# A change to a kernel

A Trainium2 kernel in raw Bass. Each change is traced through the code before it is run; then its result is given, and at the end why.

## The inputs

The reference program's inputs, by name, type and shape:

~~~text
x: float32 [4096, 512]
adj: int32 [4096, 4096]
L0_gnn_Wq: float32 [512, 512]
L0_gnn_bq: float32 [512]
L0_gnn_Wk: float32 [512, 512]
L0_gnn_bk: float32 [512]
L0_gnn_Wv: float32 [512, 512]
L0_gnn_bv: float32 [512]
L0_gnn_Wo: float32 [512, 512]
L0_gnn_bo: float32 [512]
L0_gnn_W1: float32 [2048, 512]
L0_gnn_b1: float32 [2048]
L0_gnn_W2: float32 [512, 2048]
L0_gnn_b2: float32 [512]
L0_gnn_ln1_g: float32 [512]
L0_gnn_ln1_b: float32 [512]
L0_gnn_ln2_g: float32 [512]
L0_gnn_ln2_b: float32 [512]
~~~

## The kernel

This version passes the check below. Parts that the changes do not touch are left out, as marked.

~~~python
import numpy as np
import concourse.bass as bass
from concourse import mybir
from contextlib import ExitStack
F32 = mybir.dt.float32
F32R = mybir.dt.float32r
BF16 = mybir.dt.bfloat16
F16 = mybir.dt.float16
I32 = mybir.dt.int32
U32 = mybir.dt.uint32
U8 = mybir.dt.uint8
ALU = mybir.AluOpType
# ... lines 13 to 15 left out
N = 4096
D = 512
# ... lines 18 to 22 left out
CD = D // P
CF = F // P
QT = 64
T = N // QT
HP = H // 2
VW = 2 * DK + 1
KVW = D + HP * VW
G = 512
NG = N // G
TG = G // P
TQ = G // QT
BYTES = QT // 8
WORDS = BYTES // 4
KVX = KVW + T * WORDS
# ... lines 37 to 46 left out
NB = 6
ROUNDS = (T * (N // KEYS) + NB - 1) // NB
IMAX = (ROUNDS + 2) * NB
B = N // P
CELL = B
# ... lines 52 to 65 left out
def project_and_list(nc, a, q_tab, kv_tab, cell_tab, rec_tab, it_tile, it_reset, it_last, rounds, early, zero):
    with ExitStack() as ctx:
# ... lines 68 to 70 left out
        with ExitStack() as loaded:
            raw = lambda name, cols: loaded.enter_context(nc.sbuf_tensor(f"qkv_{name}", [P, CD, cols], F32))
            w = [raw(f"w_{n}", D) for n in "qkv"]
            x = [raw(f"x_{b}", G) for b in range(2)]
        w_low = [sb(f"w_low_{n}", [P, CD, D], F32R) for n in "qkv"]
        x_low = [sb(f"x_low_{b}", [P, CD, G], F32R) for b in range(2)]
        w_high = [sb(f"w_high_{n}", [P, CD, D], F32R) for n in "qkv"]
        x_high = [sb(f"x_high_{b}", [P, CD, G], F32R) for b in range(2)]
        bq = sb("bq", [P, CD])
# ... lines 80 to 82 left out
        q = [sb(f"q_{b}", [P, TQ, HP, QT]) for b in range(2)]
        kv = [sb(f"kv_{b}", [P, TG, KVW]) for b in range(2)]
        flag = [sb(f"flag_{b}", [P, B, QT], U8) for b in range(2)]
        either = sb("either", [P, TQ, B], I32)
        red = sb("red", [P, TQ, B])
        found = sb("found", [P, TQ, B])
        ADJ = 4
        adj = sb("adj", [P, ADJ, B, QT], I32)
        bits = sb("bits", [P, B, T, WORDS], I32)
        own = sb("own", [P, T])
        own_half = sb("own_half", [P, T, 2])
        below = sb("below", [P, P])
        ident = sb("ident", [P, P])
        dump = sb("dump", [P, T])
        zeros = sb("zeros", [P, 1])
        weight = sb("weight", [P, B])
        cell = sb("cell", [P, T])
        iota_item = sb("iota_item", [P, IMAX])
        ones = sb("ones", [P, P])
        minus = sb("minus", [T, P])
        word = sb("word", [P, T, 2])
        cnt = sb("cnt", [P, T])
        gi = sb("gi", [P, T], I32)
        gf = sb("gf", [P, T])
        cum = sb("cum", [P, T])
        place = sb("place", [P, TQ])
        filled = sb("filled", [P, TQ])
        index = sb("index", [P, T], I32)
        end = sb("end", [T, 1])
        blk = sb("blk", [P, BLOCKS])
        need = sb("need", [P, 2])
        blocks = sb("blocks", [P, 1], I32)
        room = adj[:, :, :, :].rearrange("p n b q -> p (n b q)").bitcast(F32)
        part = lambda n, cols: room[:, n * WIDE:n * WIDE + cols]
        cells = room[:, 0:2 * WIDE].rearrange("p (w k) -> p w k", k=2)
        low = [part(2 + n, WIDE) for n in range(2)]
        top = [part(4 + n, WIDE) for n in range(2)]
        since = [part(6 + n, WIDE) for n in range(2)]
        z = [part(8 + n, W) for n in range(8)]
        past = room[0:T - 1, 8 * WIDE:8 * WIDE + 1 + IMAX]
        diag = room[0:T, 9 * WIDE + IMAX:9 * WIDE + IMAX + T]
        rnd = room[:, 9 * WIDE + IMAX + T:9 * WIDE + IMAX + T + IMAX // NB]
        rec = room[:, 16 * WIDE:16 * WIDE + REC * W // CK].bitcast(I32).rearrange("p (w r) -> p w r", r=REC)
        q_ps = ps("q_ps", [P, 2, G])
        kv_ps = ps("kv_ps", [P, 4, D])
        l_ps = ps("l_ps", [P, 2, BANK])
        w_in = [sem(f"w_in_{n}") for n in "qkv"]
        b_in, c_in = sem("b_in"), sem("c_in")
        early_in, zero_set = sem("early_in"), sem("zero_set")
        x_in = [sem(f"x_in_{b}") for b in range(2)]
        q_out = [sem(f"q_out_{b}") for b in range(2)]
        kv_out = [sem(f"kv_out_{b}") for b in range(2)]
        zeroed = sem("zeroed")
        zeros_out, zeros_set = sem("zeros_out"), sem("zeros_set")
        q_sum, q_done = sem("q_sum"), sem("q_done")
        kv_sum, kv_done = sem("kv_sum"), sem("kv_done")
        bias_done = sem("bias_done")
        w_high_done, w_low_done = sem("w_high_done"), sem("w_low_done")
        x_high_done, x_low_done = sem("x_high_done"), sem("x_low_done")
        adj_in = [sem(f"adj_in_{b}") for b in range(ADJ)]
        own_in = sem("own_in")
        own_done, flag_done = sem("own_done"), sem("flag_done")
        pairs_done, fours_done, bits_done = (sem(f"{name}_done") for name in ("pairs", "fours", "bits"))
        bits_out = sem("bits_out")
        cnt_done = sem("cnt_done")
        base_done = sem("base_done")
        placed = sem("placed")
        scattered = sem("scattered")
        past_done, tile_sum, tile_read = sem("past_done"), sem("tile_sum"), sem("tile_read")
        counted = sem("counted")
        cells_free, cells_in = sem("cells_free"), sem("cells_in")
        rec_done, rec_out = sem("rec_done"), sem("rec_out")
        chain = sem("chain")
        passed = sem("passed")
        block = ctx.enter_context(nc.Block())
        CONSTS = ("own", "below", "ident", "dump", "weight", "cell", "iota_item")
# ... lines 159 to 168 stand in the diff
        @block.sync
        def _(sp):
            for n, name in enumerate(("wqT", "wkT", "wvT")):
                sp.dma_start(w[n][:, :, :], a[name].rearrange("(c p) o -> p c o", p=P)).then_inc(w_in[n], 16)
            for t in range(T):
                if t >= ADJ:
                    wait_alone(sp, passed, (flag_done, t - ADJ + 1))
                sp.dma_start(adj[:, t % ADJ, :, :], a["adj_tab"][t * N:(t + 1) * N, :].rearrange("(p b) q -> p b q", b=B))\
                    .then_inc(adj_in[t % ADJ], 16)
                if t == ADJ - 1:
                    sp.wait_ge(zeroed, 1)
                    for n in range(4):
# ... lines 181 to 206 stand in the diff
            sp.wait_ge(bits_out, 16)
        @block.gpsimd
        def _(pool):
            pool.dma_start(own_half[:, :, :], a["own_half"].rearrange("p (t h) -> p t h", h=2)).then_inc(own_in, 16)
            pool.dma_start(bq[:, :], a["bq"]).then_inc(b_in, 16)
            for row in (0, 32):
                pool.dma_start(bk[row:row + 1, :], a["bk"].rearrange("(a o) -> a o", a=1)).then_inc(b_in, 16)
            pool.memset(q[1][:, :, :, :], 0.0).then_inc(zeroed, 1)
            for b in range(2):
                for c in range(HP):
                    at = D + c * VW + DK
                    pool.memset(kv[b][:, :, at:at + 1], 1.0).then_inc(zeroed, 1)
            pool.wait_ge(zeros_out, 16 * 4)
            def scatter(n):
                wait_alone(pool, passed, (placed, n + 1))
                for t in range(n * TQ, (n + 1) * TQ):
                    pool.indirect_dma_start(out=cell_tab, out_offset=bass.IndirectOffsetOnAxis(ap=index[:, t:t + 1].bitcast(U32), axis=0),
                                            in_=word[:, t, :], in_offset=None).then_inc(scattered, 16)
            for n in range(NG):
                scatter(n)
            pool.wait_ge(scattered, 16 * T)
        @block.tensor
        def _(pe):
            PASSES = ((0, 0), (1, 0), (0, 1))
            weight_part = lambda n, k: (w_high[n][:, :, :], w_low[n][:, :, :])[k]
            row_part = lambda b, k: (x_high[b][:, :, :], x_low[b][:, :, :])[k]
            TERMS = [(i, l, k) for l, k in PASSES for i in range(CD)]
            def sums(n):
                pe.wait_ge(cnt_done, n + 1)
                tiles = slice(n * TQ, (n + 1) * TQ)
                at = n * 2 * TQ
                pe.matmul(l_ps[:, 0, at:at + TQ], below[:, :], cnt[:, tiles], start=True, stop=True)
                pe.matmul(l_ps[:, 0, at + TQ:at + 2 * TQ], ones[:, :], cnt[:, tiles], start=True, stop=True).then_inc(base_done, 1)
            def items(n):
                (lo, hi), step = TILES[n // 2], n % 2
                pe.wait_ge(past_done, 1)
                if n >= 2:
                    pe.wait_ge(tile_read, n - 1)
                out = l_ps[:, 1 - step, 0:hi - lo]
                mm = pe.matmul(out, ones[0:T - 1, :], past[:, 1 + lo:1 + hi], start=True, stop=not step)
                if step:
                    mm = pe.matmul(out, minus[0:T - 1, :], past[:, lo:hi], start=False, stop=True)
                mm.then_inc(tile_sum, 1)
            def chunk(n):
                if n in SUMS:
                    sums(SUMS[n])
                if n in PAST:
                    items(PAST[n])
            def group(g):
# ... lines 256 to 258 left out
                for c in range(CD):
# ... lines 260 to 263 left out
                    if g or c >= 2:
                        pe.wait_ge(q_done, g * CD + c - 1)
# ... lines 266 to 274 left out
                for t in range(TG):
                    for n in range(2):
                        at = 2 * t + n
                        chunk(g * CHUNKS + CD + at)
# ... lines 279 to 282 left out
                        if at >= 4 or g:
                            pe.wait_ge(kv_done, g * 2 * TG + at - 3)
                        for i, l, k in TERMS:
                            mm = pe.matmul(kv_ps[:, at % 4, :], row_part(b, l)[:, i, t * P:(t + 1) * P], weight_part(1 + n, k)[:, i, :],
                                           start=(i, l, k) == TERMS[0], stop=n == 1 and (i, l, k) == TERMS[-1])
                        if n == 0:
                            mm = pe.matmul(kv_ps[:, at % 4, :], pick[:, :], bk_parts[:, :], start=False, stop=True)
                        mm.then_inc(kv_sum, 1)
            for g in range(NG):
                group(g)
        @block.scalar
        def _(act):
            def load(g):
                act.dma_start(x[g % 2][:, :, :], a["xT"][:, g * G:(g + 1) * G].rearrange("(c p) n -> p c n", p=P))\
                    .then_inc(x_in[g % 2], 16)
            load(0)
            load(1)
            for dst, name in zip((own, below, ident, dump, weight, cell, iota_item), CONSTS):
                act.dma_start(dst[:, :], a[name]).then_inc(c_in, 16)
            def split(g):
                act.wait_ge(x_in[g % 2], g // 2 * 16 + 16)
                act.activation(x_high[g % 2][:, :, :], x[g % 2][:, :, :], ACT.Copy).then_inc(x_high_done, 1)
            split(0)
            for n in range(3):
                act.wait_ge(w_in[n], 16)
                act.activation(w_high[n][:, :, :], w[n][:, :, :], ACT.Copy).then_inc(w_high_done, 1)
            split(1)
            act.wait_ge(bias_done, 1)
            act.wait_ge(b_in, 16 * 3)
            for row in (0, 32):
                act.activation(bk_parts[row:row + 1, :], bk[row:row + 1, :], ACT.Copy).then_inc(bias_done, 1)
            act.wait_ge(zeroed, 1 + 2 * HP)
            def items(n):
                (lo, hi), step = TILES[n // 2], n % 2
                to, scale = ((it_tile, float(WORDS)), (it_reset, -RESET))[step]
                act.wait_ge(tile_sum, n + 1)
                act.activation(to[:, lo:hi], l_ps[:, 1 - step, 0:hi - lo], ACT.Copy, scale=scale).then_inc(tile_read, 1)
            def evicted(n):
                if n in PAST_READ:
                    items(PAST_READ[n])
            def group(g):
                b = g % 2
                if g >= 2:
                    act.wait_ge(q_out[b], g // 2 * 16)
                if g == 1:
                    act.wait_ge(zeros_out, 16 * 4)
                for c in range(CD):
                    evicted(g * CHUNKS + c)
# ... lines 331 to 337 stand in the diff
                    split(g + 1)
                if g >= 2:
                    act.wait_ge(kv_out[b], g // 2 * 16)
                for t in range(TG):
                    at = g * 2 * TG + 2 * t
                    evicted(g * CHUNKS + CD + 2 * t)
                    act.wait_ge(kv_sum, at + 1)
                    act.activation(kv[b][:, t, 0:D], kv_ps[:, at % 4, :], ACT.Copy).then_inc(kv_done, 1)
                    evicted(g * CHUNKS + CD + 2 * t + 1)
                    act.wait_ge(kv_sum, at + 2)
                    both = kv[b][:, t, D:KVW].rearrange("p (c v) -> p c v", v=VW)
                    heads = kv_ps[:, (at + 1) % 4, :].rearrange("p (c j d) -> p c j d", j=2, d=DK)
                    act.activation(both[:, :, 0:DK], heads[:, :, 0, :], ACT.Copy)
# ... lines 351 to 357 stand in the diff
                group(g)
            for b in range(2):
                act.wait_ge(q_out[b], 16 * NG // 2)
                act.wait_ge(kv_out[b], 16 * NG // 2)
            for dst, src in early:
                act.dma_start(dst, src).then_inc(early_in, 16)
            act.wait_ge(counted, 1)
            act.wait_ge(zeros_set, 1)
            for buffer in zero:
                act.activation(buffer, zeros[:, :].unsqueeze(2).broadcast_to([P, CK, KVX]), ACT.Copy).then_inc(zero_set, 1)
            act.wait_ge(zero_set, len(zero))
            act.wait_ge(early_in, 16 * len(early))
        @block.vector
        def _(dve):
            at = 0
            def link(ins):
                nonlocal at
                at = at + 1
                ins.then_inc(chain, 1)
                dve.wait_ge(chain, at)
            link(dve.memset(ones[:, :], 1.0))
            link(dve.memset(minus[:, :], -1.0))
            link(dve.memset(zeros[:, :], 0.0))
            dve.sem_inc(zeros_set, 1)
            link(dve.memset(pick[:, :].bitcast(F32), 0.0))
            link(dve.memset(bk_parts[:, :].bitcast(F32), 0.0))
            link(dve.tensor_copy(pick[0:1, :], ones[0:1, :]))
            dve.tensor_copy(pick[32:33, :], ones[32:33, :]).then_inc(bias_done, 1)
            def split(g):
                b = g % 2
                dve.wait_ge(x_high_done, g + 1)
                dve.tensor_tensor(x_low[b][:, :, :], x[b][:, :, :], x_high[b][:, :, :].bitcast(F32), ALU.subtract)\
                   .then_inc(x_low_done, 1)
            split(0)
            for n in range(3):
                dve.wait_ge(w_high_done, n + 1)
                dve.tensor_tensor(w_low[n][:, :, :], w[n][:, :, :], w_high[n][:, :, :].bitcast(F32), ALU.subtract)\
                   .then_inc(w_low_done, 1)
            def add_own(t):
                dve.wait_ge(adj_in[t % ADJ], t // ADJ * 16 + 16)
                rows = adj[:, t % ADJ, :, :].rearrange("p b q -> p (b q)")
                for h in range(2):
                    diagonal = rows[:, h * B:h * B + (B - 1) * (QT + 1) + 1:QT + 1]
                    dve.tensor_scalar(diagonal, diagonal, own_half[:, t, h:h + 1], None, op0=ALU.add).then_inc(own_done, 1)
            def pack(t):
                x = flag[t % 2][:, :, :].bitcast(I32)
                dve.wait_ge(own_done, 2 * t + 2)
                dve.tensor_scalar(flag[t % 2][:, :, :], adj[:, t % ADJ, :, :], 0.0, None, op0=ALU.not_equal).then_inc(flag_done, 1)
                dve.wait_ge(flag_done, t + 1)
                out = bits[:, :, t, :]
                for half, shift, done, to in ((4 * WORDS, 1, pairs_done, x), (2 * WORDS, 2, fours_done, x), (WORDS, 4, bits_done, out)):
                    dve.scalar_tensor_tensor(to[:, :, 0:half], x[:, :, half:2 * half], shift, x[:, :, 0:half],
                                             op0=ALU.logical_shift_left, op1=ALU.bitwise_or).then_inc(done, 1)
                    dve.wait_ge(done, t + 1)
            def marks(n):
                tiles = slice(n * TQ, (n + 1) * TQ)
                dve.wait_ge(bits_done, (n + 1) * TQ)
                first, second = (bits[:, :, tiles, n].rearrange("p b t -> p t b") for n in range(WORDS))
                link(dve.tensor_tensor(either[:, :, :], first, second, ALU.bitwise_or))
                link(dve.scalar_tensor_tensor(found[:, :, :], either[:, :, :], 0.0, own[:, tiles].unsqueeze(2).broadcast_to([P, TQ, B]),
                                              op0=ALU.not_equal, op1=ALU.max))
                link(dve.tensor_reduce(cnt[:, tiles], found[:, :, :], AX.X, ALU.add))
                dve.sem_inc(cnt_done, 1)
                link(dve.tensor_tensor(red[:, :, :], found[:, :, :], weight[:, :].unsqueeze(1).broadcast_to([P, TQ, B]), ALU.mult))
                link(dve.tensor_reduce(word[:, tiles, 0], red[:, :, 0:LOW], AX.X, ALU.add))
                link(dve.tensor_reduce(word[:, tiles, 1], red[:, :, LOW:B], AX.X, ALU.add))
                link(dve.tensor_tensor(word[:, tiles, 1], word[:, tiles, 1], cell[:, tiles], ALU.add))
            def starts(n):
                tiles = slice(n * TQ, (n + 1) * TQ)
                lower, total = (l_ps[:, 0, n * 2 * TQ + k * TQ:n * 2 * TQ + (k + 1) * TQ] for k in range(2))
                dve.wait_ge(base_done, n + 1)
                link(dve.tensor_scalar(gi[:, tiles], total, float(KEYS - 1), None, op0=ALU.add))
                link(dve.tensor_scalar(gi[:, tiles], gi[:, tiles], KEYS.bit_length() - 1, None, op0=ALU.arith_shift_right))
                link(dve.tensor_copy(gf[:, tiles], gi[:, tiles]))
                link(dve.tensor_tensor_scan(cum[:, tiles], ones[:, 0:TQ], gf[:, tiles], cum[:, n * TQ - 1:n * TQ] if n else 0.0,
                                            op0=ALU.mult, op1=ALU.add))
                link(dve.tensor_tensor(gf[:, tiles], cum[:, tiles], gf[:, tiles], ALU.subtract))
                link(dve.scalar_tensor_tensor(place[:, :], gf[:, tiles], float(KEYS), lower, op0=ALU.mult, op1=ALU.add))
                link(dve.tensor_scalar(filled[:, :], cnt[:, tiles], 0.0, None, op0=ALU.is_gt))
                link(dve.scalar_tensor_tensor(place[:, :], place[:, :], float(CELL), dump[:, tiles], op0=ALU.add, op1=ALU.subtract))
                link(dve.tensor_tensor(place[:, :], place[:, :], filled[:, :], ALU.mult))
                link(dve.tensor_tensor(index[:, tiles], place[:, :], dump[:, tiles], ALU.add))
                dve.sem_inc(placed, 1)
            dve.wait_ge(own_in, 16)
            for t in range(2):
                add_own(t)
                pack(t)
            dve.wait_ge(bias_done, 3)
            dve.tensor_tensor(bk_parts[32:33, :], bk[32:33, :], bk_parts[32:33, :].bitcast(F32), ALU.subtract).then_inc(bias_done, 1)
            split(1)
            dve.wait_ge(c_in, 16 * len(CONSTS))
            for n in range(NG):
                for i in range(TQ):
                    t = n * TQ + i
                    if t in SPLITS:
                        split(SPLITS[t])
# ... lines 454 to 460 stand in the diff
            link(dve.tensor_tensor(diag[:, :], cum[0:T, :], ident[0:T, 0:T], ALU.mult))
            link(dve.tensor_reduce(end[:, :], diag[:, :], AX.X, ALU.add))
            link(dve.memset(past[:, 0:1], 0.0))
            link(dve.tensor_scalar(past[:, 1:1 + IMAX], iota_item[0:T - 1, :], end[0:T - 1, 0:1], None, op0=ALU.is_ge))
            dve.sem_inc(past_done, 1)
            link(dve.tensor_scalar(it_last[:, :], cum[:, :], -1.0, float(P), op0=ALU.add, op1=ALU.mult))
            last = cum[:, T - 1:T]
            link(dve.tensor_scalar(rnd[:, :], iota_item[:, 0:IMAX:NB], last, None, op0=ALU.is_lt))
            link(dve.tensor_reduce(need[:, 0:1], rnd[:, :], AX.X, ALU.add))
            link(dve.tensor_copy(rounds[:, 0:1], need[:, 0:1]))
            link(dve.tensor_scalar(rounds[:, 1:2], need[:, 0:1], -1.0, None, op0=ALU.add))
            link(dve.tensor_scalar(need[:, 1:2], need[:, 0:1], float(NB), float(NB), op0=ALU.mult, op1=ALU.add))
            link(dve.tensor_scalar(blk[:, :], iota_item[:, 0:IMAX:ITEMS], need[:, 1:2], None, op0=ALU.is_lt))
            link(dve.tensor_reduce(need[:, 1:2], blk[:, :], AX.X, ALU.add))
# ... lines 475 to 481 stand in the diff
                nonlocal at
                at = k * LINKS + links_from
                links = 0
                def do(ins):
                    nonlocal links
                    links += 1
                    link(ins)
                dve.wait_ge(cells_in, k * 32 + 32)
                z0, z1, z2, z3, z4, z5, z6, z7 = z
                i0, i1, i2, i3, i4, i5, i6, i7 = (ap.bitcast(I32) for ap in z)
                do(dve.scalar_tensor_tensor(since[0], cells[:, :, 1], 0.0, iota_item[:, 1:WIDE + 1], op0=ALU.is_gt, op1=ALU.mult))
                lows, tops, begun = cells[:, :, 0], cells[:, :, 1], since[0]
                lo, turn = 0, 0
                for step in (1, 2, 4, 8, 16):
                    here, back = slice(lo + step, WIDE), slice(lo, WIDE - step)
                    new_low, new_top, new_begun = low[turn], top[turn], since[1 - turn]
                    do(dve.scalar_tensor_tensor(new_low[:, here], tops[:, here], 0.0, lows[:, back], op0=ALU.is_equal, op1=ALU.mult))
                    do(dve.tensor_tensor(new_low[:, here], new_low[:, here], lows[:, here], ALU.add))
                    do(dve.tensor_tensor(new_top[:, here], tops[:, here], tops[:, back], ALU.max))
# ... lines 501 to 506 stand in the diff
                do(dve.tensor_scalar(i3, i1, 1, 0x555555, op0=ALU.logical_shift_right, op1=ALU.bitwise_and))
                do(dve.scalar_tensor_tensor(i3, i3, -1.0, i1, op0=ALU.mult, op1=ALU.add))
                do(dve.tensor_scalar(i4, i3, 2, 0x333333, op0=ALU.logical_shift_right, op1=ALU.bitwise_and))
                do(dve.tensor_scalar(i3, i3, 0x333333, None, op0=ALU.bitwise_and))
                do(dve.scalar_tensor_tensor(i3, i3, 1.0, i4, op0=ALU.mult, op1=ALU.add))
                do(dve.tensor_scalar(i4, i3, 4, None, op0=ALU.logical_shift_right))
                do(dve.scalar_tensor_tensor(i3, i3, 1.0, i4, op0=ALU.mult, op1=ALU.add))
                do(dve.tensor_scalar(i3, i3, 0x0F0F0F, None, op0=ALU.bitwise_and))
                do(dve.tensor_scalar(i4, i3, 255, None, op0=ALU.bitwise_and))
                do(dve.tensor_tensor(z5, z0, i4, ALU.is_ge))
                do(dve.tensor_tensor(z6, z5, i4, ALU.mult))
                do(dve.tensor_scalar(i7, i3, 8, 255, op0=ALU.logical_shift_right, op1=ALU.bitwise_and))
                do(dve.scalar_tensor_tensor(i4, i4, 1.0, i7, op0=ALU.mult, op1=ALU.add))
                do(dve.tensor_tensor(z7, z0, i4, ALU.is_ge))
                do(dve.tensor_tensor(z5, z5, z7, ALU.add))
                do(dve.tensor_tensor(z7, z7, i4, ALU.mult))
                do(dve.tensor_tensor(z6, z6, z7, ALU.max))
                do(dve.tensor_scalar(i3, i3, 16, None, op0=ALU.logical_shift_right))
                do(dve.scalar_tensor_tensor(i4, i4, 1.0, i3, op0=ALU.mult, op1=ALU.add))
                do(dve.tensor_tensor(z7, z0, i4, ALU.is_ge))
                do(dve.tensor_tensor(z5, z5, z7, ALU.add))
                do(dve.tensor_tensor(z7, z7, i4, ALU.mult))
                do(dve.tensor_tensor(z6, z6, z7, ALU.max))
                do(dve.tensor_tensor(z0, z0, z6, ALU.subtract))
                do(dve.tensor_scalar(i3, i2, SUB * (CELL // SUB - 1), None, op0=ALU.logical_shift_left))
                do(dve.tensor_tensor(i1, i1, i3, ALU.bitwise_or))
                do(dve.tensor_scalar(i3, z5, float(SUB), None, op0=ALU.mult))
                do(dve.tensor_tensor(i1, i1, i3, ALU.logical_shift_right))
                do(dve.tensor_scalar(i1, i1, 2 ** SUB - 1, None, op0=ALU.bitwise_and))
                do(dve.tensor_copy(z6, i1))
                for n in range(SUB - 1):
                    do(dve.tensor_scalar(i3, z6.bitcast(I32), 23, 23, op0=ALU.logical_shift_right, op1=ALU.logical_shift_left))
                    do(dve.scalar_tensor_tensor(z4, z0, n + 0.5, z3, op0=ALU.is_gt, op1=ALU.mult))
                    do(dve.tensor_tensor(z6, z6, z4, ALU.subtract))
                do(dve.tensor_scalar(i3, z6.bitcast(I32), 23, None, op0=ALU.logical_shift_right))
                do(dve.tensor_scalar(z4, z6, 0.0, None, op0=ALU.is_gt))
                do(dve.scalar_tensor_tensor(z5, z5, float(SUB), i3, op0=ALU.mult, op1=ALU.add))
                do(dve.tensor_scalar(i3, i2, SUB, P - 1, op0=ALU.logical_shift_right, op1=ALU.bitwise_and))
                do(dve.scalar_tensor_tensor(z5, i3, float(CELL), z5, op0=ALU.mult, op1=ALU.add))
                do(dve.scalar_tensor_tensor(z1, z5, -126.0, z4, op0=ALU.add, op1=ALU.mult))
                part = lambda c: rec[:, :, c:c + CK]
                pairs_of = lambda ap: ap.rearrange("p (f c) -> p f c", c=CK)
                do(dve.tensor_scalar(part(REC_K), pairs_of(z1), -1.0, None, op0=ALU.add))
                do(dve.tensor_scalar(part(REC_NONE).bitcast(F32), pairs_of(z4), 0.0, None, op0=ALU.is_equal))
                assert links == LINKS, links
# ... lines 552 to 554 left out
            with dve.Fori(0, count) as k:
                decode(k)
def attend(nc, kv, spread, q_tab, kv_tab, rec_tab, it_tile, it_reset, rounds, ctx_out, ident_in, which_in):
    with ExitStack() as ctx:
# ... lines 559 to 565 left out
        which = sb("which", [P, QT], I32)
        R2, R3 = 2, 3
        rec = ring("rec", NB, [P, REC], I32)
        qT = ring("qT", R3, [P, HP, QT])
        words = ring("words", R3, [P, CK, WORDS], I32)
        hits = sb("hits", [P, CK, QT], I32)
# ... lines 572 to 605 left out
        class Item:
            def __init__(self, k, b):
                self.k, self.b = k + b // NB, b % NB
                self.i = self.k * NB + self.b
                self.uses = self.k * 16 + 16
            def ahead(self, n):
                return Item(self.k, self.b + n)
            def reused(self, n):
                return not (isinstance(self.i, int) and self.i < n)
            def use(self, n):
                return self.k * (NB // n) + (self.b // n + 1)
        def each_step(engine, step, count):
            for b in range(NB):
                step(Item(0, b))
            with engine.Fori(1, count) as k:
                for b in range(NB):
                    step(Item(k, b))
        REC_AHEAD, KV_AHEAD, WORDS_AHEAD, Q_AHEAD = NB + 2, NB - 1, 4, R3
        @block.sync
        def _(sp):
            count = sp.value_load(rounds[0:1, 0:1], min_val=2, max_val=ROUNDS)
# ... lines 627 to 632 left out
            def load_q(it):
                if it.reused(R3):
                    wait_alone(sp, passed, (s_done, it.i - R3 + 1))
                tile = sp.value_load(it_tile[0:1, bass.ds(it.i, 1)], min_val=0, max_val=(T - 1) * WORDS)
# ... lines 637 to 642 left out
            def step(it):
                load_q(it.ahead(Q_AHEAD))
                if it.reused(1):
                    store(Item(it.k - 1 if it.b == 0 else it.k, NB - 1 if it.b == 0 else it.b - 1))
                load_rec(it.ahead(REC_AHEAD))
                if isinstance(it.i, int) and it.i < len(spread):
                    dst, src = spread[it.i]
                    sp.dma_start(dst, src).then_inc(spread_in, 16)
            for b in range(NB):
                load_rec(Item(0, b))
                if b == 1:
                    sp.dma_start(ident[:, :], ident_in).then_inc(const_in, 16)
                    sp.dma_start(which[:, :], which_in).then_inc(const_in, 16)
                if b < Q_AHEAD:
                    load_q(Item(0, b))
            for b in range(NB, REC_AHEAD):
                load_rec(Item(0, b))
            each_step(sp, step, count)
            last = sp.value_load(rounds[0:1, 1:2], min_val=1, max_val=ROUNDS - 1)
            store(Item(last, NB - 1))
            for b in range(R3):
                wait_alone(sp, passed, (ctx_stored[b], count * (NB // R3 * 16)))
            sp.wait_ge(spread_in, 16 * len(spread))
            for b in range(NB):
                wait_alone(sp, passed, (rec_in[b], count * 16 + 16 * len(range(b, REC_AHEAD, NB))))
            for b in range(R3):
                wait_alone(sp, passed, (q_in[b], count * (NB // R3 * 16) + (16 * len(range(b, Q_AHEAD, R3)))))
        @block.gpsimd
        def _(pool):
            count = pool.value_load(rounds[0:1, 0:1], min_val=2, max_val=ROUNDS)
            def gather(out, src, index, **bounds):
                return pool.indirect_dma_start(out=out, out_offset=None, in_=src,
                                               in_offset=bass.IndirectOffsetOnAxis(ap=index.bitcast(U32), axis=0), **bounds)
            def load_kv(it):
                wait_alone(pool, passed, (rec_in[it.b], it.uses))
                if it.reused(NB):
                    wait_alone(pool, passed, (pv_done, (it.i - NB + 1) * U))
                for c in range(CK):
                    gather(kv[it.b][:, c, :].bitcast(I32), kv_tab.bitcast(I32), rec[it.b][:, REC_K + c:REC_K + c + 1],
                           bounds_check=N - 1, oob_is_err=False).then_inc(kv_in[it.b], 16)
            def take_words(it):
                tile = pool.value_load(it_tile[0:1, bass.ds(it.i, 1)], min_val=0, max_val=(T - 1) * WORDS)
                wait_alone(pool, passed, (kv_in[it.b], it.uses * CK))
                if it.reused(R3):
                    wait_alone(pool, passed, (maskT_done, (it.i - R3 + 1) * CK))
                pool.tensor_copy(words[it.b % R3][:, :, :], kv[it.b][:, :, bass.ds(KVW + tile, WORDS)].bitcast(I32)).then_inc(words_done, 1)
# ... lines 689 to 698 stand in the diff
        @block.tensor
        def _(pe):
            pe.wait_ge(const_in, 32)
            pe.wait_ge(init, 3)
            count = pe.value_load(rounds[0:1, 0:1], min_val=2, max_val=ROUNDS)
            def keysT(it, u):
                if u == 0:
                    pe.wait_ge(kv_in[it.b], it.uses * CK)
                if u or it.reused(1):
                    pe.wait_ge(tr_read, it.i * U + u)
                for n in range(HB * CK):
                    at, c = (u * HB + n // CK) * P, n % CK
                    mm = pe.transpose(tr_ps[:, n * P:(n + 1) * P], kv[it.b][:, c, at:at + P], ident[:, :])
                mm.then_inc(tr_done, 1)
            def scores(it):
                r = it.b % R2
                pe.wait_ge(maskT_done, (it.i + 1) * CK)
                pe.wait_ge(q_in[it.b % R3], it.use(R3) * 16)
                pe.wait_ge(tr_read, (it.i + 1) * U)
                if it.reused(R2):
                    pe.wait_ge(p_done, (it.i - R2 + 1) * U)
                for c in range(CK):
                    for j in range(U):
                        pe.matmul(s_ps[:, r, j, :].rearrange("p (u k) -> p u k", k=KEYS)[:, :, c * P:(c + 1) * P],
                                  maskT[r][:, c, :, :].rearrange("p n q -> p (n q)"), ident_b[:, :].unsqueeze(1).broadcast_to([P, HB, P]),
                                  start=c == 0, stop=False, skip_group_check=True)
                for u in range(HB):
                    for j, n in ((0, 0), (1, 1), (0, 1), (1, 0)):
                        of, to, c = slice(j * DK, (j + 1) * DK), slice(n * QT, (n + 1) * QT), 2 * u + n
                        mm = pe.matmul(s_ps[to, r, j, u * KEYS:(u + 1) * KEYS], qT[it.b % R3][of, c, :], kT[r][of, c, :],
                                       start=False, stop=True, tile_position=(j * DK, n * QT),
                                       skip_group_check=True)
                mm.then_inc(s_done, 1)
            def probT(it, j):
                pe.wait_ge(p_done, it.i * U + j + 1)
                if it.reused(1):
                    pe.wait_ge(pT_read, (it.i - 1) * U + j + 1)
                for n in range(HB * CK):
                    m, c = j * HB + n // CK, n % CK
                    mm = pe.transpose(pT_ps[:, j, n * P:(n + 1) * P], s[it.b % R2][:, m, c * P:(c + 1) * P], ident[:, :])
                mm.then_inc(pT_done, 1)
            def values(it):
                if it.reused(1):
# ... lines 742 to 759 left out
            for b in range(3):
                for u in range(U):
                    keysT(Item(0, b), u)
                if b < 2:
                    scores(Item(0, b))
            each_step(pe, step, count)
        @block.scalar
        def _(act):
            act.wait_ge(const_in, 32)
            count = act.value_load(rounds[0:1, 0:1], min_val=2, max_val=ROUNDS)
# ... lines 770 to 799 left out
            for b in range(3):
                for u in range(U):
                    keysT(Item(0, b), u)
            probs(Item(0, 0))
            each_step(act, step, count)
        @block.vector
        def _(dve):
# ... lines 807 to 811 left out
            count = dve.value_load(rounds[0:1, 0:1], min_val=2, max_val=ROUNDS)
# ... lines 813 to 865 left out
            for b in range(2):
                masks(Item(0, b), b * (MASK + STAT))
                stats(Item(0, b), b * (MASK + STAT) + MASK)
            masks(Item(0, 2), 2 * (MASK + STAT))
            each_step(dve, step, count)
def feed_forward(nc, x_rows, ctx_items, it_last, weights, rest, vec, raw, xr, b_v, b_1, ident_in, out):
    with ExitStack() as ctx:
# ... lines 873 to 876 left out
        high = [sb(f"high_{n}", [P, CD * D if n == 0 else CD * F], F32R) for n in range(3)]
        b1 = sb("b1", [P, CF])
        bv = sb("bv", [P, CD])
# ... lines 880 to 882 left out
        cT = [sb(f"cT_{n}", [P, CD, RF], F32R) for n in range(2)]
        hT = [sb(f"hT_{n}", [P, CD, RF], F32R) for n in range(2)]
# ... lines 885 to 919 left out
        TB = CD // FB
        SLICE = CD * D
        SLICES = [(n, s) for n in range(3) for s in range(1 if n == 0 else CD * F // SLICE)]
        ready = lambda n: max(i for i, (m, _) in enumerate(SLICES) if m == n) + 1
        def each_group(engine, step):
            with engine.Fori(0, NF // 2 - 1) as pair:
# ... lines 926 to 968 left out
        def _(pe):
            pe.wait_ge(c_in, 16 * 3)
            def transposes(g, kind, src):
                for n in range(TB):
# ... lines 973 to 975 left out
                    for j in range(FB):
                        for t in range(TF):
                            c = n * FB + j
                            mm = pe.transpose(tr_ps[:, n % 2, (j * TF + t) * P:(j * TF + t + 1) * P],
                                              src[:, t, c * P:(c + 1) * P], ident[:, :])
                    mm.then_inc(tr_done, 1)
            PASSES = ((0, 0), (1, 0), (0, 1))
            def part(n, k):
                return (high, rest)[k][n].rearrange("p (c o) -> p c o", c=CD if n < 2 else CF)
# ... lines 985 to 987 left out
            def attn_rows(g):
# ... lines 989 to 991 left out
                for t in range(TF):
                    if not first(g):
                        pe.wait_ge(wo_read, g * TF + t - 1)
                    todo = [(i, l, k) for i in range(CD) for l, k in PASSES]
# ... lines 996 to 1002 left out
            def hidden(g, n):
                if not (first(g) and n < 2):
                    pe.wait_ge(relu_done, g * HB1 + n - 1)
                todo = [(i, l, k) for i in range(CD) for l, k in PASSES]
# ... lines 1007 to 1049 left out
        def _(act):
# ... lines 1051 to 1056 left out
            assert HB1 == 2 * (len(SLICES) - ready(1))
# ... lines 1058 to 1218 left out
def layer(nc, a):
    dram = lambda name, shape, dt=F32: nc.dram_tensor(name, shape, dt, kind="Internal").ap()
    q_tab = dram("q_tab", [T * P, HP * QT])
    kv_tab = dram("kv_tab", [N, KVX])
    cell_tab = dram("cell_tab", [DUMP + T * P, 2])
    rec_tab = dram("rec_tab", [BLOCKS * SPAN // CK, REC], I32)
    ctx_items = dram("ctx_items", [IMAX * P, HP * (DK + 1)])
    with ExitStack() as ctx:
        sb = lambda name, shape, dt: ctx.enter_context(nc.sbuf_tensor(name, shape, dt))
        it_tile = sb("it_tile", [P, IMAX], I32)
        it_reset = sb("it_reset", [P, IMAX], F32)
        it_last = sb("it_last", [P, T], I32)
        rounds = sb("rounds", [P, 2], I32)
        sizes = (("woT", CD, CD * D), ("w1T", CD, CD * F), ("w2T", CF, CF * D))
        with ExitStack() as ahead:
            vec = ahead.enter_context(nc.sbuf_tensor("vec", [P, 6, D], F32))
            w = [ahead.enter_context(nc.sbuf_tensor(f"w_{name}", [P, cols], F32)) for name, _, cols in sizes]
            kv = [ahead.enter_context(nc.sbuf_tensor(f"kv_{b}", [P, CK, KVX], F32)) for b in range(NB)]
        early = [(raw[:, :].rearrange("p (c o) -> p c o", c=c), a[name].rearrange("(c p) o -> p c o", p=P))
                 for raw, (name, c, _) in zip(w, sizes)]
        dst, src = early.pop()
        spread = [(dst[:, c:c + CD, :], src[:, c:c + CD, :]) for c in range(0, CF, CD)]
        early += [(vec[:, n, :], a[name].rearrange("(a o) -> a o", a=1).broadcast_to([P, D]))
                  for n, name in enumerate(("bo", "g1", "be1", "b2", "g2", "be2"))]
        project_and_list(nc, a, q_tab, kv_tab, cell_tab, rec_tab, it_tile, it_reset, it_last, rounds, early, [b[:, :, :] for b in kv])
        sb("vec_place", [P, 6, D], F32)
        with ExitStack() as kept:
# ... lines 1246 to 1248 left out
            for b in range(NB):
                place(f"place_kv_{b}", CK * KVX)
            attend(nc, kv, spread, q_tab, kv_tab, rec_tab, it_tile, it_reset, rounds, ctx_items, a["ident"], a["which"])
# ... lines 1252 to 1255 left out
def constants():
    p = np.arange(P)
    t = np.arange(T)
    own = p[:, None] * B // QT == t[None, :]
# ... lines 1260 to 1262 left out
    return {
# ... lines 1264 to 1268 left out
        "own_half": (p[:, None] == np.arange(2 * T)[None, :]).astype(np.float32),
        "dump": (DUMP + t[None, :] * P + p[:, None]).astype(np.float32),
        "weight": np.tile(2.0 ** (np.arange(B) % LOW), (P, 1)).astype(np.float32),
        "cell": (((t[None, :] + 1) * P + p[:, None]) * 2 ** SUB).astype(np.float32),
    }
def kernel(**inputs):
# ... lines 1275 to 1281 left out
    for k, v in {"wqT": "Wq", "wkT": "Wk", "wvT": "Wv", "woT": "Wo", "w1T": "W1", "w2T": "W2", "xT": "x"}.items():
        arrays[k] = np.ascontiguousarray(given[v].T)
    for k in ("bq", "bv", "b1"):
        arrays[k] = np.ascontiguousarray(arrays[k].reshape(-1, P).T)
    arrays["x"] = np.ascontiguousarray(given["x"])
    arrays["adj_tab"] = np.ascontiguousarray(given["adj"].reshape(T, QT, N).transpose(0, 2, 1).reshape(T * N, QT))
# ... lines 1288 to 1295 left out
~~~

## The check

Each version is built for the chip and then run in the instruction-level simulator with its race detector on. The run must end, and the outputs must be finite and agree with the reference within bounds. A version can fail by a data race, a semaphore race, a deadlock, NaN or inf, wrong values, a read of memory that it has not written, or a refusal by the build. The simulator fills memory that was never written with NaN and refuses most reads of bytes that still belong to an earlier tile.

## Change 1, to the kernel above

~~~diff
--- before.py
+++ after.py
@@ -159,10 +159,9 @@
         TILES = [(n, min(n + BANK, IMAX)) for n in range(0, IMAX, BANK)]
         SPLITS = {9 * g: g for g in range(2, NG)}
         CHUNKS = 3 * CD
-        SUMS = {10 * (n + 1) + (4 if n + 1 < NG else 3): n for n in range(NG)}
+        SUMS = {11 * n + (9 if n + 1 < NG else 6): n for n in range(NG)}
         PAST = {86: 0, 87: 1, 89: 2, 90: 3, 92: 4, 93: 5}
         PAST_READ = {87: 0, 88: 1, 90: 2, 91: 3, 93: 4, 94: 5}
-        LATE_KV, LATE_Q = NG - 3, NG - 2
         q_rows = lambda g: (q_tab[g * TQ * P:(g + 1) * TQ * P, :].rearrange("(t p) f -> p t f", p=P),
                             q[g % 2][:, :, :, :].rearrange("p t c q -> p t (c q)"))
         kv_rows = lambda g: (kv_tab[g * G:(g + 1) * G, 0:KVW].rearrange("(t p) f -> p t f", p=P), kv[g % 2][:, :, :])
@@ -181,26 +180,34 @@
                         sp.dma_start(cell_tab[n * (DUMP // 4):(n + 1) * (DUMP // 4), :].rearrange("(p f) a -> p (f a)", p=P),
                                      q[1][:, :, :, :].rearrange("p t c q -> p (t c q)")[:, 0:FILL // 2]).then_inc(zeros_out, 16)
             sp.wait_ge(flag_done, T - ADJ // 2)
-            sp.wait_ge(kv_done, (LATE_KV + 1) * 2 * TG)
-            sp.dma_start(*kv_rows(LATE_KV)).then_inc(kv_out[LATE_KV % 2], 16)
-            sp.wait_ge(q_done, (LATE_Q + 1) * CD)
-            sp.dma_start(*q_rows(LATE_Q)).then_inc(q_out[LATE_Q % 2], 16)
-            sp.wait_ge(bits_done, T)
-            sp.dma_start(kv_tab[:, KVW:KVX].bitcast(I32).rearrange("(p b) f -> p b f", b=B),
-                         bits[:, :, :, :].rearrange("p b t n -> p b (t n)")).then_inc(bits_out, 16)
+            sp.wait_ge(kv_done, (NG - 2) * 2 * TG)
+            sp.dma_start(*kv_rows(NG - 3)).then_inc(kv_out[(NG - 3) % 2], 16)
             sp.wait_ge(counted, 1)
             sp.wait_ge(scattered, 16 * T)
             count = sp.value_load(blocks[0:1, 0:1], min_val=1, max_val=BLOCKS)
-            with sp.Fori(0, count) as k:
+            def block_of(k):
                 wait_alone(sp, passed, (cells_free, k + 1))
                 sp.dma_start(cells[:, 0:W, :], cell_tab[bass.ds(k * SPAN, SPAN), :].rearrange("(p f) a -> p f a", p=P))\
                     .then_inc(cells_in, 16)
                 sp.dma_start(cells[:, W:WIDE, :],
                              cell_tab[bass.ds(k * SPAN + W, SPAN), :].rearrange("(p f) a -> p f a", p=P)[:, 0:CELL, :])\
                     .then_inc(cells_in, 16)
+            def rec_of(k):
                 wait_alone(sp, passed, (rec_done, k + 1))
                 sp.dma_start(rec_tab[bass.ds(k * (SPAN // CK), SPAN // CK), :].rearrange("(p f) r -> p (f r)", p=P),
                              rec[:, :, :].rearrange("p f r -> p (f r)")).then_inc(rec_out, 16)
+            block_of(0)
+            sp.wait_ge(bits_done, T)
+            sp.dma_start(kv_tab[:, KVW:KVX].bitcast(I32).rearrange("(p b) f -> p b f", b=B),
+                         bits[:, :, :, :].rearrange("p b t n -> p b (t n)")).then_inc(bits_out, 16)
+            sp.wait_ge(q_done, (NG - 1) * CD)
+            sp.dma_start(*q_rows(NG - 2)).then_inc(q_out[(NG - 2) % 2], 16)
+            sp.wait_ge(kv_done, (NG - 1) * 2 * TG)
+            sp.dma_start(*kv_rows(NG - 2)).then_inc(kv_out[(NG - 2) % 2], 16)
+            rec_of(0)
+            with sp.Fori(1, count) as k:
+                block_of(k)
+                rec_of(k)
             for b in range(2):
                 sp.wait_ge(q_out[b], 16 * NG // 2)
                 sp.wait_ge(kv_out[b], 16 * NG // 2)
@@ -331,7 +338,7 @@
                     act.wait_ge(q_sum, g * CD + c + 1)
                     act.activation(q[b][:, :, c, :], q_ps[:, c % 2, :].rearrange("p (t q) -> p t q", q=QT),
                                    ACT.Identity, bias=bq[:, c:c + 1]).then_inc(q_done, 1)
-                if g != LATE_Q:
+                if g != NG - 2:
                     act.wait_ge(q_done, (g + 1) * CD)
                     act.dma_start(*q_rows(g)).then_inc(q_out[b], 16)
                 if g and g + 1 < NG:
@@ -351,7 +358,7 @@
                     act.activation(both[:, :, DK + 1:VW], heads[:, :, 1, :], ACT.Copy).then_inc(kv_done, 1)
                 if g + 2 < NG:
                     load(g + 2)
-                if g != LATE_KV:
+                if g not in (NG - 3, NG - 2):
                     act.wait_ge(kv_done, (g + 1) * 2 * TG)
                     act.dma_start(*kv_rows(g)).then_inc(kv_out[b], 16)
             for g in range(NG):
@@ -454,7 +461,7 @@
                     if t >= 2:
                         add_own(t)
                         pack(t)
-                    if n and i == TQ - 2:
+                    if n and i == 3:
                         starts(n - 1)
                 marks(n)
             starts(NG - 1)
@@ -475,7 +482,6 @@
             link(dve.tensor_copy(blocks[:, :], need[:, 1:2]))
             dve.sem_inc(counted, 1)
             dve.sem_inc(cells_free, 1)
-            dve.wait_ge(tile_sum, 2 * len(TILES))
             count = dve.value_load(blocks[0:1, 0:1], min_val=1, max_val=BLOCKS)
             links_from, LINKS = at, 83
             def decode(k):
@@ -501,6 +507,7 @@
                     do(dve.tensor_tensor(new_begun[:, here], begun[:, here], begun[:, back], ALU.max))
                     lows, tops, begun = new_low, new_top, new_begun
                     lo, turn = lo + step, 1 - turn
+                dve.wait_ge(tile_sum, 2 * len(TILES))
                 do(dve.tensor_tensor(z0, iota_item[:, CELL + 1:WIDE + 1], begun[:, CELL:], ALU.subtract))
                 do(dve.tensor_copy(i1, lows[:, CELL:]))
                 do(dve.tensor_copy(i2, tops[:, CELL:]))
@@ -689,10 +696,12 @@
             def step(it):
                 load_kv(it.ahead(KV_AHEAD))
                 take_words(it.ahead(WORDS_AHEAD))
+            assert WORDS_AHEAD == KV_AHEAD - 1
             for b in range(KV_AHEAD):
                 load_kv(Item(0, b))
-            for b in range(WORDS_AHEAD):
-                take_words(Item(0, b))
+                if b >= 2:
+                    take_words(Item(0, b - 2))
+            take_words(Item(0, WORDS_AHEAD - 1))
             each_step(pool, step, count)
             for b in range(NB):
                 wait_alone(pool, passed, (kv_in[b], count * (16 * CK) + 16 * CK * len(range(b, KV_AHEAD, NB))))
~~~

### Trace

1. The diff, hunk by hunk.
- `SUMS` gets new chunk numbers: PE trips that write `l_ps[:, 0, ...]`, wait `cnt_done` and raise `base_done`. `LATE_KV` and `LATE_Q` go.
- SP: `kv_rows(NG - 3)` stays early. `bits`, `q_rows(NG - 2)` and now `kv_rows(NG - 2)` follow `block_of(0)`. The loop becomes trip 0 plus `sp.Fori(1, count)`.
- ACT: the q test is renamed, and group 6's kv store leaves ACT.
- DVE: `starts(n - 1)` moves from i = 6 to i = 3.
- DVE: the wait on `tile_sum` moves into `decode`, after the prefix steps.
- Pool in `attend`: `take_words` is interleaved with `load_kv`.

2. Numbers: T = 64, TQ = 8, NG = 8, CD = 4, TG = 4, CHUNKS = 12. New `SUMS` keys: 9, 20, 31, 42, 53, 64, 75 for n = 0..6, and 77 + 6 = 83 for n = 7. All are distinct and below 96, so every `sums` is issued once and in order of n. Group 0 holds chunk 9 and group 1 chunk 20. Group 6 (72..83) holds both 75 and 83. Group 7 holds only `PAST`.

3. Can chunk 9 hang, being earlier than the old 14? PE waits there for `cnt_done` 1, which `marks(0)` raises after t = 7. DVE before that needs `x_high_done` 2, `w_high_done` 3, `bias_done`, `c_in`, `own_in` and adj loads 0..7. ACT, the DMA queues and Pool's first `zeroed` supply them without PE. The first entry of `SPLITS` is t = 18. No edge leads back to PE. `below` is safe too: DVE passes `dve.wait_ge(c_in, 16 * len(CONSTS))` before `marks(0)`, and `ones` is a linked memset.

4. Does the earlier `starts` close a cycle with a later `split`? `starts(n-1)` stands at t = 8n + 3, after that trip's split; splits are at t = 9g.
- n = 1, t = 11: waits `base_done` 1, chunk 9. Chunk 20 then needs `marks(1)`, t = 15. Fine.
- n = 2: split(2) at t = 18, then starts(1) at t = 19 on chunk 20. Split(2) needs ACT's `split(2)` in group 1 after its q evictions, chunks 12..15, ahead of 20.
- n = 3: split(3) and starts(2) both at t = 27, split first; starts(2) needs chunk 31, whose `marks(2)` is past.
- n = 4: starts(3) at t = 35 now precedes split(4) at t = 36. It needs chunk 42 in group 3; split(4) feeds group 4, from chunk 48. 42 is earlier, so PE gets there without split(4).
- n = 5: starts(4) at 43 needs 53; split(5) feeds 60. n = 6: starts(5) at 51 needs 64; split(6) feeds 72. n = 7: starts(6) at 59 needs 75; split(7) at 63 feeds 84.
- Chunk 83 needs `marks(7)`, hence split(7), hence ACT `split(7)` in group 6 after q evictions at chunks 72..75. Earlier than 83.
Every wait points to an earlier chunk; no cycle.

5. PSUM bank 0: can PE write for `sums(n+1)` while DVE reads totals of n? The Trainium skill's PSUM page makes two engines in one bank and quadrant at once an error. `sums(n+1)` waits `cnt_done` n+2, raised in `marks(n+1)`, which follows `starts(n)` on DVE, each read closed by `link`. The last one, `starts(7)`, precedes `past_done`, on which `items` waits. Two matmuls with start=True in one bank clear bits, not data, and neither column range accumulates. Ordered.

6. Does the moved `tile_sum` wait let DVE overwrite `past` under PE? `past` starts at `8 * WIDE` of `room`. Before the new wait, `decode` writes `since[0]`, then `low`, `top`, `since`: parts 2..7, the last ending at 8 * WIDE. `cells` fills 0..2 * WIDE by DMA. The first write at 8 * WIDE is `z0`, right after the moved wait. `TILES` covers IMAX = 1038 in three, so the value is 6, the total of the six `PAST` entries; later trips pass at once. The wait is not a `do`, so LINKS stays 83. `cells_in` for trip 0 does not depend on `tile_sum`.

7. SP order and deadlock. SP waits `flag_done` 62 and `kv_done` 48, stores kv 5, then `counted`. ACT group 7 needs `kv_out[1]` ≥ 48 (groups 1, 3, 5) before evicting kv; kv 5 is issued ahead of `counted`, so that holds. Group 6 needs `kv_out[0]` ≥ 48 (0, 2, 4), all ACT's. `counted` needs chunk 83, group 6, without kv 6 or q 6. `scattered` needs Pool and `placed` 8. After `block_of(0)`: `bits_done` 64 is reached by DVE's `pack(63)`, ahead of `counted`, and `q_done` 28 and `kv_done` 56 are reached by ACT group 6, none of whose waits needs SP's late stores. `rec_of(0)` waits `rec_done`, which needs `tile_sum` 6 from PE group 7; kv 5 is stored and q 6, kv 6 are already issued. ACT's final waits of 64 are met by those stores plus its own group 7. No cycle.

8. Do late stores confuse semaphores or data? kv 6 raises `kv_out[0]` only after `kv_done` 56, which follows ACT's wait for 48. q 6 is the same, with `q_done` 28. `kv[0]` and `q[0]` are not written after group 6, since group 7 uses index 1. Four stores each give 16 * 4 = 64. `kv_rows` and the `bits` columns of `kv_tab` are disjoint. `bits` is not part of `room`, so `cells` landing first does not harm it.

9. Trip 0 with Python integer: `bass.ds(0, SPAN)` and `bass.ds(W, SPAN)` are static; the offset forms match the loop's. Waits are 1 and 1, as before.

10. `Fori(1, count)` with `min_val=1`: for count = 1 the loop must run no trip. Whether `Fori` tests first is not printed and the Trainium skill does not say; `attend` uses the same form with `min_val=2`. With many neighbours per tile the count is likely above 1, as a tile of 64 queries touches many keys. W and ITEMS are left out, so this remains open.

11. Pool prologue: loads 0, 1, 2, take 0, load 3, take 1, load 4, take 2, take 3. `take_words(0)` waits `kv_in[0]` 32, already issued. Loads 0..4 wait only on `rec_in`, which SP issues without Pool. `take_words(3)` waits `maskT_done` 2, from words 0; it comes after all loads, as before. The same four items reach `words_done` in order, into slots 0, 1, 2, 0. The assertion 4 == 5 - 1 holds.

12. Scatter order: `placed` rises earlier, but Pool passes `zeros_out` first, and `index` and `word` columns of each n are distinct from those DVE writes next.

13. Weighing: no cycle, race or stale read was found. The riskiest new access is the prefix work running while PE still reads `past`; it is closed by parts 2..7 ending at 8 * WIDE and by the wait before `z0`. The residual doubt is a zero-trip loop and unseen lines. The forecast is a pass.

Verdict before the run: it passes the check (chance of passing: 88 in 100).

### Result

The version deadlocked.

~~~text
DeadlockException: Deadlock detected!
simulate(): machine quiescent with 5 timeline(s) still parked — deadlock:
  The program has branches, so an instruction said to be still to come may never run.
  Core 0: SP is stuck at I-295 (EventSemaphore, just before kernel.py:197): qkv_rec_done (Sem146) is 1 and must be >= 2. Everything found on this core that adds to it has run; DVE I-3706 (EventSemaphore, just after kernel.py:557) is the last in program order.
  Core 0: ACT is stuck at I-3721 (EventSemaphore, just before kernel.py:778): barrier_Pool_Activation_PE_DVE_SP_release (Sem97) is 0 and must be >= 1. PL I-3730 (EventSemaphore, just before kernel.py:679) would add 4, but comes 1 instruction after I-3729, where PL is stuck; 2 more instructions would add to it.
  Core 0: PE is stuck at I-3723 (EventSemaphore, just before kernel.py:712): barrier_Pool_Activation_PE_DVE_SP_release (Sem97) is 0 and must be >= 1. PL I-3730 (EventSemaphore, just before kernel.py:679) would add 4, but comes 1 instruction after I-3729, where PL is stuck; 2 more instructions would add to it.
  Core 0: DVE is stuck at I-3725 (EventSemaphore, just before kernel.py:816): barrier_Pool_Activation_PE_DVE_SP_release (Sem97) is 0 and must be >= 1. PL I-3730 (EventSemaphore, just before kernel.py:679) would add 4, but comes 1 instruction after I-3729, where PL is stuck; 2 more instructions would add to it.
  ... the rest is left out
~~~

## Trying a fix

Step 10 left this open. SP's line wants `rec_done` 2 and finds 1, every adder run: DVE left `dve.Fori(0, count)` after one trip, so count is 1, yet `sp.Fori(1, count)` ran k = 1. Starting at 0 restores a trip; stores placed after the loop still follow block 0's load.

~~~diff
--- before.py
+++ after.py
@@ -197,5 +197,7 @@
                 sp.dma_start(rec_tab[bass.ds(k * (SPAN // CK), SPAN // CK), :].rearrange("(p f) r -> p (f r)", p=P),
                              rec[:, :, :].rearrange("p f r -> p (f r)")).then_inc(rec_out, 16)
-            block_of(0)
+            with sp.Fori(0, count) as k:
+                block_of(k)
+                rec_of(k)
             sp.wait_ge(bits_done, T)
             sp.dma_start(kv_tab[:, KVW:KVX].bitcast(I32).rearrange("(p b) f -> p b f", b=B),
@@ -205,8 +207,4 @@
             sp.wait_ge(kv_done, (NG - 1) * 2 * TG)
             sp.dma_start(*kv_rows(NG - 2)).then_inc(kv_out[(NG - 2) % 2], 16)
-            rec_of(0)
-            with sp.Fori(1, count) as k:
-                block_of(k)
-                rec_of(k)
             for b in range(2):
                 sp.wait_ge(q_out[b], 16 * NG // 2)
~~~

SP and DVE now make the same number of trips, at least one. The loop waits for `tile_sum` 6 through DVE, but PE and ACT in group 7 need only kv 5, stored earlier, and no late store. Group 6's buffers are not rewritten, and each output semaphore still reaches 64. ACT's final waits merely come later. The `attend` loops have a minimum of 2. The remaining risk is a second fault in `attend`, hidden so far by the deadlock. Chance of passing: 90 in 100.

The patched version passed the check.

The pass confirms that a loop from 0 ends the wait; it was not run on a chip. The patch cures the fault but adds order: the `bits`, q 6 and kv 6 stores now follow the last record wait, giving up their overlap with block 0's decoding and undoing the peel. "each output semaphore still reaches 64" is false of `bits_out` and, with one block, of `rec_out`: each reaches 16. No other printed `Fori(1, count)` needs the same mending; the trip count of the `Fori` in `each_group` rests on `NF`, whose line is left out.

## Why change 1 failed

A `Fori` needs at least one trip: by this evidence it does not skip an empty range. The rule comes from the message and the code's `min_val` values. Before the change, `sp.Fori(0, count)` under `min_val=1` always had a trip to make.

If the same loop is emitted for the chip, it hangs too: the Trainium skill's page on debugging hangs lists unsatisfiable semaphore waits as a cause. Not run.

The trace in hindsight. Step 10 reached the place, "for count = 1 the loop must run no trip", then let it go with "the count is likely above 1, as a tile of 64 queries touches many keys". That argument concerns items, while `count` is a number of blocks, each covering `ITEMS` items; many keys per tile do not give two blocks. No arithmetic backed it.

The printed code held the warning. Every `Fori(1, count)` in `attend` follows a load with `min_val=2`; every `Fori(0, count)` in the passing kernel follows `min_val=1`. Both bounds guarantee one trip. The change raised the start to 1 and kept `min_val=1`, so the declared range admits an empty loop. Step 10 noted the `min_val=2` and drew nothing from it.

Step 7's "No cycle" tested only trip 0 of SP, and step 13 ranked the open point below the overlap on `past`. The closures of that overlap and of the `SUMS` order, steps 6 and 4, agree with the runs: the patched version leaves those lines as the change wrote them, and it passed.

To carry over. When the first trip of a `Fori` is peeled off, check that the declared `min_val` of its count still leaves at least one trip, and that the count really keeps to that bound (writing `min_val=2` here would not have made the count of 1 any larger); the body ran once here on an empty range and waited for an increment that no engine makes.
